# A change to a kernel

A Trainium2 kernel in Tile for eight cores. Each change is traced through the code before it is run; then its result is given, and at the end why.

## The inputs

From the reference program:

~~~python
kernel_name = 'mk_xattn_ffn_d1_seqx_r4_c97a85'
~~~

The reference program's inputs, by name, type and shape, before any split over the cores:

~~~text
x: bfloat16 [8, 512, 256]
ctx_1024: bfloat16 [8, 512, 256]
L0_xattn_w_igate: bfloat16 [4, 768]
L0_xattn_b_igate: bfloat16 [4]
L0_xattn_w_fgate: bfloat16 [4, 768]
L0_xattn_b_fgate: bfloat16 [4]
L0_xattn_ln_weight: bfloat16 [256]
L0_ffn_w_gate: bfloat16 [768, 256]
L0_ffn_w_up: bfloat16 [768, 256]
L0_ffn_w_down: bfloat16 [256, 768]
~~~

## The kernel

This version passes the check below.

~~~python
import math
import ml_dtypes
import numpy as np
import concourse.bass as bass
from concourse import mybir
from concourse.libnrt import CoreAddress
from concourse.replica_groups import get_dma_mask_from_physical, logical_to_physical_core_id
ALL = ("core_a", "core_b", "hbm")
GROUPS = [list(range(8))]
NEG = -1.0e30
def input_shard_spec():
    return {
        "x": (ALL, None, None),
        "ctx_1024": (ALL, None, None),
        "L0_ffn_w_gate": (ALL, None),
        "L0_ffn_w_up": (ALL, None),
        "L0_ffn_w_down": (ALL, None),
    }
def _consts():
    eye = np.eye(128, dtype=np.float32)
    tri = np.triu(np.ones((128, 128), np.float32))
    cf = np.concatenate([eye, tri, np.ones((128, 128), np.float32)], axis=1)
    mask = np.where(tri > 0, 0.0, NEG).astype(np.float32)
    cb = np.concatenate([eye, mask], axis=1).astype(ml_dtypes.bfloat16)
    c4 = np.zeros((4, 4 * 128 + 2 * 128 + 2 * 128 + 4 * 128 + 128 + 4), np.float32)
    o = 0
    for h in range(4):
        c4[h, o + h * 128:o + (h + 1) * 128] = -1.0
    o += 512
    for p in range(2):
        c4[2 * p, o + p * 128:o + p * 128 + 64] = -1.0
        c4[2 * p + 1, o + p * 128 + 64:o + p * 128 + 128] = -1.0
        c4[:, o + 256 + p * 128:o + 256 + (p + 1) * 128] = -c4[:, o + p * 128:o + (p + 1) * 128]
    o += 512
    for h in range(4):
        c4[h, o + h * 128:o + (h + 1) * 128] = 1.0
    o += 512
    c4[:, o:o + 128] = -1.0
    o += 128
    c4[:, o:o + 4] = np.eye(4, dtype=np.float32)
    return cf, cb, c4
def kernel(tc, ins, outs):
    nc = tc.nc
    dt = mybir.dt
    f32, bf, i16, u16 = dt.float32, dt.bfloat16, dt.int16, dt.uint16
    OP, AF, AX = mybir.AluOpType, mybir.ActivationFunctionType, mybir.AxisListType
    V, S, G, T = nc.vector, nc.scalar, nc.gpsimd, nc.tensor
    x, ctx = ins["x"], ins["ctx_1024"]
    out = outs[0]
    cf_np, cb_np, c4_np = _consts()
    cf_d = nc.inline_tensor(cf_np, name="const_f32")
    cb_d = nc.inline_tensor(cb_np, name="const_bf16")
    c4_d = nc.inline_tensor(c4_np, name="const_rows")
    pid = nc.sync.partition_id()
    with tc.sbuf_pool(name="sb", bufs=1) as sb, tc.psum_pool(name="ps", bufs=1) as ps, \
            tc.sbuf_pool(name="wk", bufs=2) as wk:
        def tile(shape, dtype, name, pool=sb, **kw):
            return pool.tile(shape, dtype, name=name, **kw)
        def psA(shape, dtype=f32, name="psa"):
            return ps.tile(shape, dtype, name=name, tag="A", bufs=2)
        def psB(shape, dtype=f32, name="psb"):
            return ps.tile(shape, dtype, name=name, tag="B", bufs=2)
        def psC(shape, dtype=f32, name="psc"):
            return ps.tile(shape, dtype, name=name, tag="C", bufs=1)
        def psY(shape, dtype=f32, name="psy"):
            return ps.tile(shape, dtype, name=name, tag="Y", bufs=1)
        def psH(shape, dtype=f32, name="psh"):
            return ps.tile(shape, dtype, name=name, tag="H", bufs=2)
        S.preload_act_table_set("natural_log_exp_and_others")
        xb = tile([128, 4, 256], bf, "xb")
        cx = tile([128, 4, 256], bf, "cx")
        cfs = tile([128, 384], f32, "cfs")
        cbs = tile([128, 256], bf, "cbs")
        c4s = tile([4, c4_np.shape[1]], f32, "c4s")
        x_v = x[0].rearrange("(c p) d -> p c d", p=128)
        c_v = ctx[0].rearrange("(c p) d -> p c d", p=128)
        nc.sync.dma_start(out=xb[:], in_=x_v)
        nc.scalar.dma_start(out=cx[:], in_=c_v)
        nc.gpsimd.dma_start(out=cbs[:], in_=cb_d[:])
        nc.sync.dma_start(out=cfs[:], in_=cf_d[:])
        nc.scalar.dma_start(out=c4s[:], in_=c4_d[:])
        wif = tile([8, 768], bf, "wif")
        nc.gpsimd.dma_start(out=wif[0:4, :], in_=ins["L0_xattn_w_igate"][:, :])
        nc.gpsimd.dma_start(out=wif[4:8, :], in_=ins["L0_xattn_w_fgate"][:, :])
        brow = tile([1, 8], bf, "brow")
        nc.sync.dma_start(out=brow[:, 0:4], in_=ins["L0_xattn_b_igate"][:].unsqueeze(0))
        nc.sync.dma_start(out=brow[:, 4:8], in_=ins["L0_xattn_b_fgate"][:].unsqueeze(0))
        lnw = tile([128, 256], bf, "lnw")
        nc.scalar.dma_start(out=lnw[:], in_=ins["L0_xattn_ln_weight"][:].unsqueeze(0).to_broadcast([128, 256]))
        wgu = tile([96, 2, 256], bf, "wgu")
        nc.sync.dma_start(out=wgu[:, 0, :], in_=ins["L0_ffn_w_gate"][:, :])
        nc.scalar.dma_start(out=wgu[:, 1, :], in_=ins["L0_ffn_w_up"][:, :])
        wd = tile([32, 768], bf, "wd")
        nc.sync.dma_start(out=wd[:], in_=ins["L0_ffn_w_down"][:, :])
        idf, tri, onef = cfs[:, 0:128], cfs[:, 128:256], cfs[:, 256:384]
        idb, maskb = cbs[:, 0:128], cbs[:, 128:256]
        negsel = c4s[:, 0:512].rearrange("k (h m) -> k h m", h=4)
        negselp = c4s[:, 512:768].rearrange("k (h m) -> k h m", h=2)
        selp = c4s[:, 768:1024].rearrange("k (h m) -> k h m", h=2)
        selc = c4s[:, 1024:1536]
        negone4 = c4s[:, 1536:1664]
        eye4 = c4s[:, 1664:1668]
        oneb = tile([1, 128], bf, "oneb")
        V.memset(oneb[:], 1.0)
        big4 = tile([4, 512], f32, "big4")
        G.memset(big4[:], -3.0e38)
        sbd = tile([128, 3, 2, 130], bf, "sbd")
        G.memset(sbd[:], 0.0)
        kTz = tile([128, 4, 512], bf, "kTz")
        G.memset(kTz[:], 0.0)
        cc = tile([128, 4], f32, "cc")
        V.memset(cc[:, 0:1], 1e-5)
        V.memset(cc[:, 1:2], math.log(8.0))
        V.memset(cc[:, 2:3], math.sqrt(64e-5) * 8e-6)
        st = tile([128, 4, 6], f32, "st")
        mv = tile([128, 4, 2], f32, "mv")
        for c in range(4):
            V.bn_stats(out=st[:, c, :], in_=xb[:, c, :])
        for c in range(4):
            V.bn_aggr(out=mv[:, c, :], in_=st[:, c, :])
        rstd = tile([128, 4], f32, "rstd")
        S.activation(rstd[:], mv[:, :, 1], AF.Ln, bias=cc[:, 0:1])
        S.activation(rstd[:], rstd[:], AF.Exp, scale=-0.5)
        q = tile([128, 4, 256], bf, "q")
        for c in range(4):
            V.tensor_scalar(q[:, c, :], xb[:, c, :], mv[:, c, 0:1], rstd[:, c:c + 1], OP.subtract, OP.mult)
        kps = psA([128, 2, 512], bf, "kps")
        for c in range(4):
            for k in range(2):
                T.transpose(kps[:, k, c * 128:(c + 1) * 128], cx[:, c, k * 128:(k + 1) * 128], idb)
        kT = tile([128, 2, 512], bf, "kT")
        S.copy(kT[:], kps[:])
        for k in range(2):
            for e in range(2):
                r = slice(e * 64, e * 64 + 64)
                G.tensor_copy(kTz[r, 2 * k + e, :], kT[r, k, :])
        wps = psA([128, 6, 8], bf, "wps")
        for k in range(6):
            T.transpose(wps[:, k, :], wif[:, k * 128:(k + 1) * 128], idb[0:8, 0:8])
        wT = tile([128, 6, 8], bf, "wT")
        V.tensor_copy(wT[:], wps[:])
        qps = psB([128, 2, 512], bf, "qps")
        for c in range(4):
            for k in range(2):
                T.transpose(qps[:, k, c * 128:(c + 1) * 128], q[:, c, k * 128:(k + 1) * 128], idb)
        qT = tile([128, 2, 512], bf, "qT")
        V.tensor_copy(qT[:, 0, :], qps[:, 0, :])
        S.copy(qT[:, 1, :], qps[:, 1, :])
        gp = psA([128, 4, 8], f32, "gp")
        for c in range(4):
            T.matmul(gp[:, c, :], lhsT=oneb[:], rhs=brow[:], start=(c == 0), stop=False)
        for c in range(4):
            cs = slice(c * 128, (c + 1) * 128)
            for k in range(4):
                T.matmul(gp[:, c, :], lhsT=kT[:, k % 2, cs], rhs=wT[:, 2 + k, :], start=False, stop=False)
        for c in range(4):
            cs = slice(c * 128, (c + 1) * 128)
            for k in range(2):
                T.matmul(gp[:, c, :], lhsT=qT[:, k, cs], rhs=wT[:, k, :], start=False, stop=(c == 3 and k == 1))
        ea = tile([128, 4, 4], f32, "ea")
        S.activation(ea[:], gp[:, :, 4:8], AF.Abs)
        S.activation(ea[:], ea[:], AF.Exp, scale=-1.0)
        S.activation(ea[:], ea[:], AF.Ln, bias=1.0)
        lf = tile([128, 4, 4], f32, "lf")
        V.tensor_scalar(lf[:], gp[:, :, 4:8], 0.0, None, OP.min)
        ig = tile([128, 4, 4], f32, "ig")
        V.tensor_copy(ig[:], gp[:, :, 0:4])
        V.tensor_tensor(lf[:], lf[:], ea[:], OP.subtract)
        pp = psA([128, 4, 4], f32, "pp")
        T.matmul(pp[:], lhsT=tri, rhs=lf[:].rearrange("p c h -> p (c h)"), start=True, stop=False)
        for c in range(3):
            for c2 in range(c + 1, 4):
                T.matmul(pp[:, c2, :], lhsT=onef, rhs=lf[:, c, :], start=False, stop=(c == 2))
        ac = tile([128, 4, 4], f32, "ac")
        V.tensor_tensor(ac[:], ig[:], pp[:], OP.subtract)
        pc = tile([128, 4, 4], f32, "pc")
        S.copy(pc[:], pp[:])
        ar_p = psA([4, 512], f32, "arp")
        for c in range(4):
            T.transpose(ar_p[:, c * 128:(c + 1) * 128], ac[:, c, :], idf)
        m = tile([4, 512], f32, "m")
        V.tensor_tensor_scan(m[:], ar_p[:], big4[:], -3.0e38, OP.max, OP.max)
        arow = tile([4, 512], f32, "arow")
        S.copy(arow[:], ar_p[:])
        mc_p = psA([128, 4, 4], f32, "mcp")
        for c in range(4):
            T.transpose(mc_p[:, c, :], m[:, c * 128:(c + 1) * 128], idf[0:4, 0:4])
        en = tile([128, 4, 4], f32, "en")
        V.tensor_tensor(en[:], pc[:], mc_p[:], OP.add)
        S.activation(en[:], en[:], AF.Exp, scale=-1.0, bias=cc[:, 1:2])
        rm = tile([4, 3, 4], f32, "rm")
        mr = m[:, 127:511:128]
        V.tensor_tensor(rm[:], mr.unsqueeze(2).to_broadcast([4, 3, 4]),
                        eye4.unsqueeze(1).to_broadcast([4, 3, 4]), OP.mult)
        rb = psA([128, 3, 4], f32, "rb")
        T.matmul(rb[:], lhsT=negone4, rhs=rm[:].rearrange("k i h -> k (i h)"), start=True, stop=True)
        wl = tile([128, 6, 4], f32, "wl")
        pairs = [(i, j) for i in range(1, 4) for j in range(i)]
        for i in range(1, 4):
            o = i * (i - 1) // 2
            V.tensor_tensor(wl[:, o:o + i, :], ac[:, 0:i, :],
                            rb[:, i - 1:i, :].to_broadcast([128, i, 4]), OP.add)
        S.activation(wl[:], wl[:], AF.Exp)
        kw = tile([128, 6, 4, 64], bf, "kw")
        for i in range(1, 4):
            o = i * (i - 1) // 2
            eng = V if i < 3 else G
            for j in range(i):
                eng.tensor_tensor(kw[:, o + j, :, :], cx[:, j, :].rearrange("p (h d) -> p h d", h=4),
                                  wl[:, o + j, :].unsqueeze(2).to_broadcast([128, 4, 64]), OP.mult)
        va = tile([128, 4, 4, 65], bf, "va")
        G.memset(va[:], 1.0)
        vm = tile([128, 16], f32, "vm")
        V.tensor_reduce(vm[:], cx[:].rearrange("p c (h d) -> p (c h) d", h=4), AX.X, OP.add)
        V.tensor_scalar(vm[:], vm[:], 1.0 / 64, None, OP.mult)
        vmv = vm[:].rearrange("p (c h) -> p c h", c=4)
        for c in range(4):
            G.tensor_tensor(va[:, c, :, 0:64], cx[:, c, :].rearrange("p (h d) -> p h d", h=4),
                            vmv[:, c, :].unsqueeze(2).to_broadcast([128, 4, 64]), OP.subtract)
        rt = tile([128, 2, 384], bf, "rt")
        for p in range(2):
            rp = psB([128, 384], f32, "rtp")
            T.matmul(rp[:], lhsT=negselp[:, p, :], rhs=m[:, 128:512], start=True, stop=False)
            T.matmul(rp[:].rearrange("p (i s) -> p i s", i=3), lhsT=selp[:, p, :],
                     rhs=mr.unsqueeze(2).to_broadcast([4, 3, 128]), start=False, stop=True)
            S.activation(rt[:, p, :], rp[:], AF.Exp)
        qs = tile([128, 2, 384], bf, "qs")
        V.tensor_tensor(qs[:], qT[:, :, 128:512], rt[:], OP.mult)
        for i in range(1, 4):
            sp = psA([128, 2, 130], f32, "sp")
            o = i * (i - 1) // 2
            for p in range(2):
                for j in range(i):
                    T.matmul(sp[:, p, :],
                             lhsT=kw[:, o + j, 2 * p:2 * p + 2, :].rearrange("p h d -> p (h d)"),
                             rhs=va[:, j, 2 * p:2 * p + 2, :].rearrange("p h d -> p (h d)"),
                             start=(p == 0 and j == 0), stop=(p == 1 and j == i - 1))
            S.copy(sbd[0:64, i - 1, :, 0:65], sp[0:64, :, 0:65])
            V.tensor_copy(sbd[64:128, i - 1, :, 65:130], sp[64:128, :, 65:130])
        sh = tile([128, 576], bf, "sh")
        def quant_w(w, nb, parts, nm):
            wv = w.rearrange("p (b e) -> p b e", e=32)
            am = tile([parts, nb], f32, "am" + nm)
            V.tensor_reduce(am[:], wv, AX.X, OP.max, apply_absolute_value=True)
            sc = tile([parts, nb], f32, "sc" + nm)
            V.tensor_scalar(sc[:], am[:], 1.0 / 7.0, 1e-12, OP.mult, OP.max)
            iv = tile([parts, nb], f32, "iv" + nm)
            V.reciprocal(iv[:], sc[:])
            qi = tile([parts, nb, 32], i16, "qi" + nm)
            V.tensor_tensor(qi[:], wv, iv[:].unsqueeze(2).to_broadcast([parts, nb, 32]), OP.mult)
            qb = tile([parts, nb, 32], bf, "qb" + nm)
            V.tensor_scalar(qb[:], qi[:], -8.0, 7.0, OP.max, OP.min)
            dq = tile([parts, nb, 32], bf, "dq" + nm)
            G.tensor_tensor(dq[:], qb[:], sc[:].unsqueeze(2).to_broadcast([parts, nb, 32]), OP.mult)
            return dq[:].rearrange("p b e -> p (b e)")
        dgu = quant_w(wgu[:].rearrange("p a b -> p (a b)"), 16, 96, "g")
        ddn = quant_w(wd[:], 24, 32, "d")
        gps = psA([128, 4, 96], bf, "gps")
        for a in range(4):
            T.transpose(gps[:, a, :], dgu[:, a * 128:(a + 1) * 128], idb[0:96, 0:96])
        S.copy(sh[:, 0:384], gps[:].rearrange("p a b -> p (a b)"))
        dps = psA([128, 6, 32], bf, "dps")
        ddv = ddn.rearrange("o (r c i) -> o c r i", r=8, c=6)
        ddt = tile([32, 6, 128], bf, "ddt")
        V.tensor_copy(ddt[:].rearrange("o c (r i) -> o c r i", r=8), ddv)
        for a in range(6):
            T.transpose(dps[:, a, :], ddt[:, a, :], idb[0:32, 0:32])
        S.copy(sh[:, 384:576], dps[:].rearrange("p a b -> p (a b)"))
        wall = tile([128, 8, 576], bf, "wall")
        with tc.collective(replica_groups=GROUPS, shared_outs=[wall[:]], sems=1) as col:
            inc = col.remote_dma_broadcast_einops(wall[:], sh[:], remote_sem=col.sems[0], repeat="R p c -> S p R c")
            col.wait_inc(col.sems[0], inc, acquire=[wall[:]])
        wgt = tile([128, 4, 6, 8, 16], bf, "wgt")
        wv_ = wall[:, :, 0:384].rearrange("p r (a c i) -> p a c r i", a=4, c=6)
        for a in range(4):
            for ic in range(6):
                G.tensor_copy(wgt[:, a, ic, :, :], wv_[:, a, ic, :, :])
        w1 = tile([128, 256], f32, "w1")
        V.tensor_scalar(w1[:], lnw[:], 1.0, None, OP.add)
        x1 = tile([128, 4, 256], f32, "x1")
        hT = [psH([128, 512], f32, f"hT{k}") for k in range(2)]
        hm = tile([128, 4], f32, "hm")
        for c in range(4):
            cs = slice(c * 128, (c + 1) * 128)
            lg = psB([128, 4, 128], f32, "lg")
            T.matmul(lg[:], lhsT=idb, rhs=maskb.unsqueeze(1).to_broadcast([128, 4, 128]), start=True, stop=False)
            for h in range(4):
                T.matmul(lg[:, h, :], lhsT=negsel[:, h, :], rhs=m[:, cs], start=False, stop=False)
            T.matmul(lg[:].rearrange("p h s -> p (h s)"), lhsT=arow[:, cs], rhs=selc, start=False, stop=True)
            qk = psC([128, 4, 128], f32, "qk")
            for h in range(4):
                T.matmul(qk[:, h, :], lhsT=kTz[:, h, cs], rhs=qT[:, h // 2, cs], start=(h == 0), stop=(h == 3))
            ex = tile([128, 4, 128], bf, "ex", wk)
            S.activation(ex[:], lg[:], AF.Exp)
            ct = tile([128, 4, 128], bf, "ct", wk)
            V.tensor_tensor(ct[:], ex[:], qk[:], OP.mult)
            y = psY([128, 4, 65], f32, "y")
            for h in range(4):
                T.matmul(y[:, h, :], lhsT=ct[:, h, :], rhs=va[:, c, h, :], start=(h == 0), stop=(c == 0 and h == 3))
            if c:
                for p in range(2):
                    T.matmul(y[:, 2 * p:2 * p + 2, :].rearrange("p h d -> p (h d)"),
                             lhsT=qs[:, p, (c - 1) * 128:c * 128], rhs=sbd[:, c - 1, p, :],
                             start=False, stop=(p == 1))
            ysq = tile([128, 4, 64], f32, "ysq", wk)
            S.activation(ysq[:], y[:, :, 0:64], AF.Square)
            nn = tile([128, 4], f32, "nn", wk)
            S.activation(nn[:], y[:, :, 64], AF.Abs)
            V.tensor_tensor(nn[:], nn[:], en[:, c, :], OP.max)
            S.activation(nn[:], nn[:], AF.Square, scale=math.sqrt(64e-5), bias=cc[:, 2:3])
            vs = tile([128, 4], f32, "vs", wk)
            V.tensor_reduce(vs[:], ysq[:], AX.X, OP.add)
            V.tensor_tensor(vs[:], vs[:], nn[:], OP.add)
            S.activation(vs[:], vs[:], AF.Ln, scale=1.0 / 64)
            S.activation(vs[:], vs[:], AF.Exp, scale=-0.5)
            yn = tile([128, 4, 64], f32, "yn", wk)
            V.tensor_tensor(yn[:], y[:, :, 0:64], vs[:].unsqueeze(2).to_broadcast([128, 4, 64]), OP.mult)
            ynf = yn[:].rearrange("p h d -> p (h d)")
            G.tensor_tensor(ynf, ynf, w1[:], OP.mult)
            G.tensor_tensor(x1[:, c, :], ynf, xb[:, c, :], OP.add)
            s2 = tile([128, 6], f32, "s2", wk)
            m2 = tile([128, 2], f32, "m2", wk)
            V.bn_stats(out=s2[:], in_=x1[:, c, :])
            V.bn_aggr(out=m2[:], in_=s2[:])
            r2 = tile([128, 1], f32, "r2", wk)
            S.activation(r2[:], m2[:, 1:2], AF.Ln, bias=cc[:, 0:1])
            S.activation(r2[:], r2[:], AF.Exp, scale=-0.5)
            hx = tile([128, 256], f32, "hx", wk)
            V.tensor_scalar(hx[:], x1[:, c, :], m2[:, 0:1], r2[:], OP.subtract, OP.mult)
            V.tensor_reduce(hm[:, c:c + 1], hx[:], AX.X, OP.max, apply_absolute_value=True)
            for k in range(2):
                T.transpose(hT[k][:, cs], hx[:, k * 128:(k + 1) * 128], idf)
        def gmax(parts, nm):
            loc = tile([128, 1], f32, "loc" + nm)
            V.tensor_reduce(loc[:], parts, AX.X, OP.max)
            tp = psA([1, 128], f32, "tp" + nm)
            T.transpose(tp[:], loc[:], idf)
            l1 = tile([1, 1], f32, "l1" + nm)
            V.tensor_reduce(l1[:], tp[:], AX.X, OP.max)
            ev = tile([1, 8], f32, "ev" + nm)
            with tc.collective(replica_groups=GROUPS, shared_outs=[ev[:]], sems=1) as col:
                inc = col.remote_dma_broadcast_einops(ev[:], l1[:], remote_sem=col.sems[0], repeat="R p c -> S p (R c)")
                col.wait_inc(col.sems[0], inc, acquire=[ev[:]])
            bp = psA([128, 8], f32, "bp" + nm)
            T.matmul(bp[:], lhsT=onef[0:1, :], rhs=ev[:], start=True, stop=True)
            g = tile([128, 1], f32, "g" + nm)
            V.tensor_reduce(g[:], bp[:], AX.X, OP.max)
            return g
        def scales(g, nm, fold=1.0, div=None):
            s_ = tile([128, 1], f32, "s" + nm)
            V.tensor_scalar(s_[:], g[:], 1.0 / 32767.0, 1e-12, OP.mult, OP.max)
            i_ = tile([128, 1], f32, "i" + nm)
            V.reciprocal(i_[:], s_[:])
            return s_, i_
        gx = gmax(hm[:], "x")
        sx, ix = scales(gx, "x")
        xi = tile([128, 2, 512], i16, "xi")
        xq = tile([128, 2, 512], bf, "xq")
        S.activation(xi[:, 0, :], hT[0][:], AF.Copy, scale=ix[:])
        V.tensor_scalar(xi[:, 1, :], hT[1][:], ix[:], None, OP.mult)
        for k in range(2):
            V.tensor_scalar(xq[:, k, :], xi[:, k, :], sx[:], None, OP.mult)
        gf = tile([128, 6, 512], f32, "gf")
        uf = tile([128, 6, 512], f32, "uf")
        gm = tile([128, 6], f32, "gm")
        um = tile([128, 6], f32, "um")
        ring = [psB, psB, psC, psY, psH, psH]
        n = 0
        for mat, dst, mx in ((0, gf, gm), (1, uf, um)):
            for ic in range(6):
                pt = ring[n % 6]([128, 512], f32, f"gu{mat}{ic}")
                n += 1
                for k in range(2):
                    T.matmul(pt[:], lhsT=wgt[:, mat * 2 + k, ic, :, :].rearrange("p r i -> p (r i)"), rhs=xq[:, k, :], start=(k == 0), stop=(k == 1))
                S.copy(dst[:, ic, :], pt[:])
                V.tensor_reduce(mx[:, ic:ic + 1], pt[:], AX.X, OP.max, apply_absolute_value=True)
        gg = gmax(gm[:], "g")
        sg, igv = scales(gg, "g")
        gu = gmax(um[:], "u")
        su, iuv = scales(gu, "u")
        hsg = tile([128, 1], f32, "hsg")
        V.tensor_scalar(hsg[:], sg[:], 0.5, None, OP.mult)
        gq = tile([128, 6, 512], i16, "gq")
        th = tile([128, 6, 512], f32, "th")
        sq = tile([128, 6, 512], u16, "sq")
        pf = tile([128, 6, 512], f32, "pf")
        uq = tile([128, 6, 512], i16, "uq")
        pm = tile([128, 6], f32, "pm")
        for ic in range(6):
            G.tensor_scalar(gq[:, ic, :], gf[:, ic, :], igv[:], 1.0, OP.mult, OP.mult)
            S.activation(th[:, ic, :], gq[:, ic, :], AF.Tanh, scale=hsg[:])
            V.tensor_scalar(sq[:, ic, :], th[:, ic, :], 32768.0, 32768.0, OP.mult, OP.add)
            V.tensor_tensor(pf[:, ic, :], gq[:, ic, :], sq[:, ic, :], OP.mult)
            V.tensor_reduce(pm[:, ic:ic + 1], pf[:, ic, :], AX.X, OP.max, apply_absolute_value=True)
            S.activation(uq[:, ic, :], uf[:, ic, :], AF.Copy, scale=iuv[:])
        gp_ = gmax(pm[:], "p")
        f1 = tile([128, 1], f32, "f1")
        V.tensor_scalar(f1[:], sg[:], 1.0 / 65536.0, None, OP.mult)
        gpr = tile([128, 1], f32, "gpr")
        V.tensor_tensor(gpr[:], gp_[:], f1[:], OP.mult)
        sp_, ip_ = scales(gpr, "p")
        cp = tile([128, 1], f32, "cp")
        V.tensor_tensor(cp[:], ip_[:], f1[:], OP.mult)
        pq = tile([128, 6, 512], i16, "pq")
        of = tile([128, 6, 512], f32, "of")
        om = tile([128, 6], f32, "om")
        for ic in range(6):
            S.activation(pq[:, ic, :], pf[:, ic, :], AF.Copy, scale=cp[:])
            V.tensor_tensor(of[:, ic, :], pq[:, ic, :], uq[:, ic, :], OP.mult)
            V.tensor_reduce(om[:, ic:ic + 1], of[:, ic, :], AX.X, OP.max, apply_absolute_value=True)
        go = gmax(om[:], "o")
        f2 = tile([128, 1], f32, "f2")
        V.tensor_tensor(f2[:], sp_[:], su[:], OP.mult)
        gor = tile([128, 1], f32, "gor")
        V.tensor_tensor(gor[:], go[:], f2[:], OP.mult)
        so, io = scales(gor, "o")
        co = tile([128, 1], f32, "co")
        V.tensor_tensor(co[:], io[:], f2[:], OP.mult)
        oi = tile([128, 6, 512], i16, "oi")
        oq = tile([128, 6, 512], bf, "oq")
        for ic in range(6):
            V.tensor_scalar(oi[:, ic, :], of[:, ic, :], co[:], None, OP.mult)
            S.activation(oq[:, ic, :], oi[:, ic, :], AF.Copy)
        ob = [tile([128, 256], bf, f"ob{c}") for c in range(4)]
        every = [tile([128, 8, 256], bf, f"every{c}") for c in range(4)]
        ring2 = [psB, psB, psC, psY]
        for c in range(4):
            pt = ring2[c]([128, 256], f32, f"dn{c}")
            for ic in range(6):
                T.matmul(pt[:], lhsT=oq[:, ic, c * 128:(c + 1) * 128],
                         rhs=wall[:, :, 384 + ic * 32:384 + (ic + 1) * 32],
                         start=(ic == 0), stop=(ic == 5))
            V.scalar_tensor_tensor(ob[c][:], pt[:], so[:], x1[:, c, :], OP.mult, OP.add)
        with tc.collective(replica_groups=GROUPS, shared_outs=[e[:] for e in every], sems=4) as col:
            for arm in tc.SwitchCoreId([mybir.EngineType.Pool], n=128):
                rank = arm.logical % 8
                base = arm.logical - rank
                root = logical_to_physical_core_id(base, 0)
                if rank:
                    peer = CoreAddress.from_physical(root)
                    mask = get_dma_mask_from_physical(logical_to_physical_core_id(arm.logical, 0), root)
                    for c in range(4):
                        col.remote_dma(every[c][:, rank], ob[c][:], remote_sem=col.sems[c], pid=peer.pnc,
                                       routing_id=peer.rid, dma_engine_mask=mask)
                else:
                    tot = sum(bin(get_dma_mask_from_physical(logical_to_physical_core_id(base + r, 0), root)).count("1")
                              for r in range(1, 8))
                    col.wait_entry_barrier(synchronizes=[e[:] for e in every])
                    for c in range(4):
                        col.wait_inc(col.sems[c], tot, acquire=[every[c][:]])
        out_v = out.rearrange("r (c p) d -> c p r d", p=128)
        with tc.If(pid == 0):
            for c in range(4):
                nc.sync.dma_start(out=out_v[c, :, 0, :], in_=ob[c][:])
                nc.sync.dma_start(out=out_v[c, :, 1:8, :], in_=every[c][:, 1:8, :])
~~~

## The check

Each version is built for the chip and then run in the instruction-level simulator with its race detector on. The run must end, and the outputs must be finite and agree with the reference within bounds. A version can fail by a data race, a semaphore race, a deadlock, NaN or inf, wrong values, a read of memory that it has not written, or a refusal by the build. The simulator fills memory that was never written with NaN and refuses most reads of bytes that still belong to an earlier tile. Tile gives a tile its slot at its first write; tiles of one tag take their slots in the order in which the code first writes them, while other ready work may be reordered; a deadlock over slots is found when the kernel is built. The race detector takes semaphore waits and drains, with what follows from them, as order. Queue order serves between TensorE's matmuls and transposes, except in the row-tile case below; on another engine it does not order a compute instruction's write after an earlier compute instruction's read, whatever the distance. It also counts as data races, when nothing orders them, two engines on one PSUM bank and 32-partition quadrant, reads included; two matmuls from different row tiles of one tiling mode into one bank and quadrant; and two Pool instructions in which different Q7 cores both read or both write the same 16 partitions, the cores being counted from each operand's start partition. A wait on an engine's compute instruction covers its earlier compute instructions. Most reads of SBUF or PSUM bytes last written under another tensor's name are refused, padding included.

## Change 1, to the kernel above

~~~diff
--- before.py
+++ after.py
@@ -8,12 +8,11 @@
 ALL = ("core_a", "core_b", "hbm")
 GROUPS = [list(range(8))]
 NEG = -1.0e30
+SLOT = [1, 2, 3, 5, 6, 7]
 def input_shard_spec():
     return {
         "x": (ALL, None, None),
         "ctx_1024": (ALL, None, None),
-        "L0_ffn_w_gate": (ALL, None),
-        "L0_ffn_w_up": (ALL, None),
         "L0_ffn_w_down": (ALL, None),
     }
 def _consts():
@@ -87,9 +86,10 @@
         nc.sync.dma_start(out=brow[:, 4:8], in_=ins["L0_xattn_b_fgate"][:].unsqueeze(0))
         lnw = tile([128, 256], bf, "lnw")
         nc.scalar.dma_start(out=lnw[:], in_=ins["L0_xattn_ln_weight"][:].unsqueeze(0).to_broadcast([128, 256]))
-        wgu = tile([96, 2, 256], bf, "wgu")
-        nc.sync.dma_start(out=wgu[:, 0, :], in_=ins["L0_ffn_w_gate"][:, :])
-        nc.scalar.dma_start(out=wgu[:, 1, :], in_=ins["L0_ffn_w_up"][:, :])
+        wgu = tile([128, 2, 256], bf, "wgu")
+        row = (pid * 6 // 8) * 128
+        nc.sync.dma_start(out=wgu[:, 0, :], in_=ins["L0_ffn_w_gate"][bass.ds(row, 128), :])
+        nc.sync.dma_start(out=wgu[:, 1, :], in_=ins["L0_ffn_w_up"][bass.ds(row, 128), :])
         wd = tile([32, 768], bf, "wd")
         nc.sync.dma_start(out=wd[:], in_=ins["L0_ffn_w_down"][:, :])
         idf, tri, onef = cfs[:, 0:128], cfs[:, 128:256], cfs[:, 256:384]
@@ -237,7 +237,7 @@
                              start=(p == 0 and j == 0), stop=(p == 1 and j == i - 1))
             S.copy(sbd[0:64, i - 1, :, 0:65], sp[0:64, :, 0:65])
             V.tensor_copy(sbd[64:128, i - 1, :, 65:130], sp[64:128, :, 65:130])
-        sh = tile([128, 576], bf, "sh")
+        sh = tile([128, 704], bf, "sh")
         def quant_w(w, nb, parts, nm):
             wv = w.rearrange("p (b e) -> p b e", e=32)
             am = tile([parts, nb], f32, "am" + nm)
@@ -253,28 +253,20 @@
             dq = tile([parts, nb, 32], bf, "dq" + nm)
             G.tensor_tensor(dq[:], qb[:], sc[:].unsqueeze(2).to_broadcast([parts, nb, 32]), OP.mult)
             return dq[:].rearrange("p b e -> p (b e)")
-        dgu = quant_w(wgu[:].rearrange("p a b -> p (a b)"), 16, 96, "g")
+        dgu = quant_w(wgu[:].rearrange("p a b -> p (a b)"), 16, 128, "g")
         ddn = quant_w(wd[:], 24, 32, "d")
-        gps = psA([128, 4, 96], bf, "gps")
+        gps = psA([128, 4, 128], bf, "gps")
         for a in range(4):
-            T.transpose(gps[:, a, :], dgu[:, a * 128:(a + 1) * 128], idb[0:96, 0:96])
-        S.copy(sh[:, 0:384], gps[:].rearrange("p a b -> p (a b)"))
+            T.transpose(gps[:, a, :], dgu[:, a * 128:(a + 1) * 128], idb)
+        S.copy(sh[:, 0:512], gps[:].rearrange("p a b -> p (a b)"))
         dps = psA([128, 6, 32], bf, "dps")
-        ddv = ddn.rearrange("o (r c i) -> o c r i", r=8, c=6)
-        ddt = tile([32, 6, 128], bf, "ddt")
-        V.tensor_copy(ddt[:].rearrange("o c (r i) -> o c r i", r=8), ddv)
         for a in range(6):
-            T.transpose(dps[:, a, :], ddt[:, a, :], idb[0:32, 0:32])
-        S.copy(sh[:, 384:576], dps[:].rearrange("p a b -> p (a b)"))
-        wall = tile([128, 8, 576], bf, "wall")
+            T.transpose(dps[:, a, :], ddn[:, a * 128:(a + 1) * 128], idb[0:32, 0:32])
+        S.copy(sh[:, 512:704], dps[:].rearrange("p a b -> p (a b)"))
+        wall = tile([128, 8, 704], bf, "wall")
         with tc.collective(replica_groups=GROUPS, shared_outs=[wall[:]], sems=1) as col:
             inc = col.remote_dma_broadcast_einops(wall[:], sh[:], remote_sem=col.sems[0], repeat="R p c -> S p R c")
             col.wait_inc(col.sems[0], inc, acquire=[wall[:]])
-        wgt = tile([128, 4, 6, 8, 16], bf, "wgt")
-        wv_ = wall[:, :, 0:384].rearrange("p r (a c i) -> p a c r i", a=4, c=6)
-        for a in range(4):
-            for ic in range(6):
-                G.tensor_copy(wgt[:, a, ic, :, :], wv_[:, a, ic, :, :])
         w1 = tile([128, 256], f32, "w1")
         V.tensor_scalar(w1[:], lnw[:], 1.0, None, OP.add)
         x1 = tile([128, 4, 256], f32, "x1")
@@ -330,30 +322,29 @@
             V.tensor_reduce(hm[:, c:c + 1], hx[:], AX.X, OP.max, apply_absolute_value=True)
             for k in range(2):
                 T.transpose(hT[k][:, cs], hx[:, k * 128:(k + 1) * 128], idf)
-        def gmax(parts, nm):
+        def gm_local(parts, nm):
             loc = tile([128, 1], f32, "loc" + nm)
             V.tensor_reduce(loc[:], parts, AX.X, OP.max)
-            tp = psA([1, 128], f32, "tp" + nm)
-            T.transpose(tp[:], loc[:], idf)
-            l1 = tile([1, 1], f32, "l1" + nm)
+            tp = psA([128, 128], f32, "tp" + nm)
+            T.matmul(tp[:], lhsT=loc[:].to_broadcast([128, 128]), rhs=idf, start=True, stop=True)
+            return tp
+        def gm_send(tp, nm):
+            l1 = tile([128, 1], f32, "l1" + nm)
             V.tensor_reduce(l1[:], tp[:], AX.X, OP.max)
-            ev = tile([1, 8], f32, "ev" + nm)
+            ev = tile([128, 8], f32, "ev" + nm)
             with tc.collective(replica_groups=GROUPS, shared_outs=[ev[:]], sems=1) as col:
                 inc = col.remote_dma_broadcast_einops(ev[:], l1[:], remote_sem=col.sems[0], repeat="R p c -> S p (R c)")
                 col.wait_inc(col.sems[0], inc, acquire=[ev[:]])
-            bp = psA([128, 8], f32, "bp" + nm)
-            T.matmul(bp[:], lhsT=onef[0:1, :], rhs=ev[:], start=True, stop=True)
-            g = tile([128, 1], f32, "g" + nm)
-            V.tensor_reduce(g[:], bp[:], AX.X, OP.max)
-            return g
-        def scales(g, nm, fold=1.0, div=None):
-            s_ = tile([128, 1], f32, "s" + nm)
-            V.tensor_scalar(s_[:], g[:], 1.0 / 32767.0, 1e-12, OP.mult, OP.max)
-            i_ = tile([128, 1], f32, "i" + nm)
+            return ev
+        def gm_scale(ev, nm, floor):
+            jk = tile([128, 8], f32, "jk" + nm)
+            s_ = tile([128, 1], f32, "scl" + nm)
+            V.tensor_scalar(jk[:], ev[:], 1.0 / 32767.0, floor, OP.mult, OP.max)
+            V.tensor_reduce(s_[:], jk[:], AX.X, OP.max)
+            i_ = tile([128, 1], f32, "inv" + nm)
             V.reciprocal(i_[:], s_[:])
             return s_, i_
-        gx = gmax(hm[:], "x")
-        sx, ix = scales(gx, "x")
+        sx, ix = gm_scale(gm_send(gm_local(hm[:], "x"), "x"), "x", 1e-12)
         xi = tile([128, 2, 512], i16, "xi")
         xq = tile([128, 2, 512], bf, "xq")
         S.activation(xi[:, 0, :], hT[0][:], AF.Copy, scale=ix[:])
@@ -365,19 +356,22 @@
         gm = tile([128, 6], f32, "gm")
         um = tile([128, 6], f32, "um")
         ring = [psB, psB, psC, psY, psH, psH]
-        n = 0
-        for mat, dst, mx in ((0, gf, gm), (1, uf, um)):
-            for ic in range(6):
-                pt = ring[n % 6]([128, 512], f32, f"gu{mat}{ic}")
-                n += 1
-                for k in range(2):
-                    T.matmul(pt[:], lhsT=wgt[:, mat * 2 + k, ic, :, :].rearrange("p r i -> p (r i)"), rhs=xq[:, k, :], start=(k == 0), stop=(k == 1))
-                S.copy(dst[:, ic, :], pt[:])
-                V.tensor_reduce(mx[:, ic:ic + 1], pt[:], AX.X, OP.max, apply_absolute_value=True)
-        gg = gmax(gm[:], "g")
-        sg, igv = scales(gg, "g")
-        gu = gmax(um[:], "u")
-        su, iuv = scales(gu, "u")
+        def proj(mat, ic, dst, mx):
+            pt = ring[ic]([128, 512], f32, f"gu{mat}{ic}")
+            for k in range(2):
+                T.matmul(pt[:], lhsT=wall[:, SLOT[ic], (mat * 2 + k) * 128:(mat * 2 + k + 1) * 128], rhs=xq[:, k, :],
+                         start=(k == 0), stop=(k == 1))
+            S.copy(dst[:, ic, :], pt[:])
+            V.tensor_reduce(mx[:, ic:ic + 1], pt[:], AX.X, OP.max, apply_absolute_value=True)
+        for ic in range(6):
+            proj(0, ic, gf, gm)
+        tpg = gm_local(gm[:], "g")
+        proj(1, 0, uf, um)
+        evg = gm_send(tpg, "g")
+        proj(1, 1, uf, um)
+        proj(1, 2, uf, um)
+        proj(1, 3, uf, um)
+        sg, igv = gm_scale(evg, "g", 1e-12)
         hsg = tile([128, 1], f32, "hsg")
         V.tensor_scalar(hsg[:], sg[:], 0.5, None, OP.mult)
         gq = tile([128, 6, 512], i16, "gq")
@@ -385,51 +379,105 @@
         sq = tile([128, 6, 512], u16, "sq")
         pf = tile([128, 6, 512], f32, "pf")
         uq = tile([128, 6, 512], i16, "uq")
+        uqa = tile([128, 6, 512], i16, "uqa")
         pm = tile([128, 6], f32, "pm")
+        proj(1, 4, uf, um)
+        proj(1, 5, uf, um)
+        tpu = gm_local(um[:], "u")
+        def f_gq(ic):
+            if ic == 0:
+                S.activation(gq[:, ic, :], gf[:, ic, :], AF.Copy, scale=igv[:])
+            else:
+                G.tensor_scalar(gq[:, ic, :], gf[:, ic, :], igv[:], 1.0, OP.mult, OP.mult)
+        def f_sq(ic):
+            (G if 0 < ic < 5 else V).tensor_scalar(sq[:, ic, :], th[:, ic, :], 32768.0, 32768.0, OP.mult, OP.add)
+        def f_pf(ic):
+            V.tensor_tensor(pf[:, ic, :], gq[:, ic, :], sq[:, ic, :], OP.mult)
+        def f_pm(ic):
+            V.tensor_reduce(pm[:, ic:ic + 1], pf[:, ic, :], AX.X, OP.max, apply_absolute_value=True)
+        def f_uqa(ic):
+            S.activation(uqa[:, ic, :], uf[:, ic, :], AF.Abs, scale=iuv[:])
+        f_gq(0)
+        f_gq(1)
+        f_gq(2)
+        S.activation(th[:, 0, :], gq[:, 0, :], AF.Tanh, scale=hsg[:])
+        S.activation(th[:, 1, :], gq[:, 1, :], AF.Tanh, scale=hsg[:])
+        f_sq(0)
+        evu = gm_send(tpu, "u")
+        f_pf(0)
+        f_sq(1)
+        f_gq(3)
+        S.activation(th[:, 2, :], gq[:, 2, :], AF.Tanh, scale=hsg[:])
+        f_pm(0)
+        f_pf(1)
+        f_sq(2)
+        f_gq(4)
+        S.activation(th[:, 3, :], gq[:, 3, :], AF.Tanh, scale=hsg[:])
+        su, iuv = gm_scale(evu, "u", 1e-12)
+        f_pm(1)
+        f_pf(2)
+        f_sq(3)
+        f_gq(5)
+        f_uqa(0)
+        S.activation(th[:, 4, :], gq[:, 4, :], AF.Tanh, scale=hsg[:])
+        f_pm(2)
+        f_pf(3)
+        f_sq(4)
+        f_uqa(1)
+        S.activation(th[:, 5, :], gq[:, 5, :], AF.Tanh, scale=hsg[:])
+        f_pm(3)
+        f_sq(5)
+        f_pf(4)
+        f_pm(4)
+        f_pf(5)
+        f_pm(5)
+        for ic in range(2, 6):
+            f_uqa(ic)
+        tpp = gm_local(pm[:], "p")
+        f1 = tile([128, 1], f32, "f1")
+        G.tensor_scalar(f1[:], sg[:], 1.0 / 65536.0, 0.0, OP.mult, OP.add)
+        e1 = tile([128, 1], f32, "e1")
+        V.tensor_scalar(e1[:], f1[:], 1e12, None, OP.mult)
+        V.reciprocal(e1[:], e1[:])
+        evp = gm_send(tpp, "p")
         for ic in range(6):
-            G.tensor_scalar(gq[:, ic, :], gf[:, ic, :], igv[:], 1.0, OP.mult, OP.mult)
-            S.activation(th[:, ic, :], gq[:, ic, :], AF.Tanh, scale=hsg[:])
-            V.tensor_scalar(sq[:, ic, :], th[:, ic, :], 32768.0, 32768.0, OP.mult, OP.add)
-            V.tensor_tensor(pf[:, ic, :], gq[:, ic, :], sq[:, ic, :], OP.mult)
-            V.tensor_reduce(pm[:, ic:ic + 1], pf[:, ic, :], AX.X, OP.max, apply_absolute_value=True)
-            S.activation(uq[:, ic, :], uf[:, ic, :], AF.Copy, scale=iuv[:])
-        gp_ = gmax(pm[:], "p")
-        f1 = tile([128, 1], f32, "f1")
-        V.tensor_scalar(f1[:], sg[:], 1.0 / 65536.0, None, OP.mult)
-        gpr = tile([128, 1], f32, "gpr")
-        V.tensor_tensor(gpr[:], gp_[:], f1[:], OP.mult)
-        sp_, ip_ = scales(gpr, "p")
-        cp = tile([128, 1], f32, "cp")
-        V.tensor_tensor(cp[:], ip_[:], f1[:], OP.mult)
+            V.tensor_scalar(uq[:, ic, :], uf[:, ic, :], iuv[:], None, OP.mult)
+        sp_, cp = gm_scale(evp, "p", e1[:])
         pq = tile([128, 6, 512], i16, "pq")
-        of = tile([128, 6, 512], f32, "of")
+        pqa = tile([128, 6, 512], i16, "pqa")
+        jo = tile([128, 512], bf, "jo")
         om = tile([128, 6], f32, "om")
         for ic in range(6):
-            S.activation(pq[:, ic, :], pf[:, ic, :], AF.Copy, scale=cp[:])
-            V.tensor_tensor(of[:, ic, :], pq[:, ic, :], uq[:, ic, :], OP.mult)
-            V.tensor_reduce(om[:, ic:ic + 1], of[:, ic, :], AX.X, OP.max, apply_absolute_value=True)
-        go = gmax(om[:], "o")
+            S.activation(pqa[:, ic, :], pf[:, ic, :], AF.Abs, scale=cp[:])
+            G.tensor_scalar(pq[:, ic, :], pf[:, ic, :], cp[:], 1.0, OP.mult, OP.mult)
+            V.tensor_tensor_reduce(jo[:], pqa[:, ic, :], uqa[:, ic, :], 1.0, 0.0, OP.mult, OP.max, om[:, ic:ic + 1])
+        tpo = gm_local(om[:], "o")
         f2 = tile([128, 1], f32, "f2")
-        V.tensor_tensor(f2[:], sp_[:], su[:], OP.mult)
-        gor = tile([128, 1], f32, "gor")
-        V.tensor_tensor(gor[:], go[:], f2[:], OP.mult)
-        so, io = scales(gor, "o")
-        co = tile([128, 1], f32, "co")
-        V.tensor_tensor(co[:], io[:], f2[:], OP.mult)
+        V.scalar_tensor_tensor(f2[:], sp_[:], f1[:], su[:], OP.mult, OP.mult)
+        e2 = tile([128, 1], f32, "e2")
+        V.tensor_scalar(e2[:], f2[:], 1e12, None, OP.mult)
+        V.reciprocal(e2[:], e2[:])
+        s_o, co = gm_scale(gm_send(tpo, "o"), "o", e2[:])
+        so = tile([128, 1], f32, "so")
+        V.tensor_tensor(so[:], s_o[:], f2[:], OP.mult)
         oi = tile([128, 6, 512], i16, "oi")
         oq = tile([128, 6, 512], bf, "oq")
-        for ic in range(6):
-            V.tensor_scalar(oi[:, ic, :], of[:, ic, :], co[:], None, OP.mult)
-            S.activation(oq[:, ic, :], oi[:, ic, :], AF.Copy)
         ob = [tile([128, 256], bf, f"ob{c}") for c in range(4)]
         every = [tile([128, 8, 256], bf, f"every{c}") for c in range(4)]
         ring2 = [psB, psB, psC, psY]
-        for c in range(4):
+        def quant_o(c):
+            cs = slice(c * 128, (c + 1) * 128)
+            V.scalar_tensor_tensor(oi[:, :, cs], pq[:, :, cs], co[:], uq[:, :, cs], OP.mult, OP.mult)
+            S.copy(oq[:, :, cs], oi[:, :, cs])
+        quant_o(0)
+        for c in range(4):
+            cs = slice(c * 128, (c + 1) * 128)
             pt = ring2[c]([128, 256], f32, f"dn{c}")
             for ic in range(6):
-                T.matmul(pt[:], lhsT=oq[:, ic, c * 128:(c + 1) * 128],
-                         rhs=wall[:, :, 384 + ic * 32:384 + (ic + 1) * 32],
+                T.matmul(pt[:], lhsT=oq[:, ic, cs], rhs=wall[:, :, 512 + ic * 32:512 + (ic + 1) * 32],
                          start=(ic == 0), stop=(ic == 5))
+            if c < 3:
+                quant_o(c + 1)
             V.scalar_tensor_tensor(ob[c][:], pt[:], so[:], x1[:, c, :], OP.mult, OP.add)
         with tc.collective(replica_groups=GROUPS, shared_outs=[e[:] for e in every], sems=4) as col:
             for arm in tc.SwitchCoreId([mybir.EngineType.Pool], n=128):
@@ -452,4 +500,5 @@
         with tc.If(pid == 0):
             for c in range(4):
                 nc.sync.dma_start(out=out_v[c, :, 0, :], in_=ob[c][:])
+            for c in range(4):
                 nc.sync.dma_start(out=out_v[c, :, 1:8, :], in_=every[c][:, 1:8, :])
~~~

### Trace

1. Hunks in order.
 - `SLOT` is added; gate and up leave `input_shard_spec`.
 - `wgu` becomes [128, 2, 256], loaded at a runtime `row`, both loads on sync.
 - `sh` grows to 704 columns.
 - The gate/up transposes become 128 wide. `ddt` goes, and the down transposes read `ddn` directly. `wall` becomes [128, 8, 704]. `wgt` and its Pool copies go.
 - `gmax`/`scales` become `gm_local`, `gm_send` and `gm_scale`; `tp` is [128,128] on tag A, and `l1`, `ev` span 128 partitions.
 - `proj` reads `wall` through `SLOT`, over tags B, B, C, Y, H, H.
 - The middle section is interleaved over S, V and Pool; `uqa`, `pqa`, `jo`, `e1`, `e2` are new; `of` goes.
 - `quant_o` works per column chunk; the output stores split into two loops.

2. Which rows does each core load? `row = (pid * 6 // 8) * 128` gives quotients for pid 0..7 of 0, 0, 1, 2, 3, 3, 4, 5. `SLOT = [1, 2, 3, 5, 6, 7]` sends block 0 to rank 1, block 1 to rank 2, block 2 to 3, block 3 to 5, block 4 to 6, block 5 to 7. All six match; ranks 0 and 4 hold duplicates. The last row is 640, and 640 + 128 = 768, the full height (8 × 96 formerly). Without a spec entry the tensors are taken as whole, as the unlisted gate weights `L0_xattn_w_igate` are. The register comes from `nc.sync.partition_id()`, and both loads are on `nc.sync`, so it is used on its own engine. How the builder bounds the quotient is not printed.

3. Is the weight layout inside `sh` right? `wgu` flattened puts gate in columns 0..255 and up in 256..511. Transpose a covers columns a*128 onward: a = 0, 1 are gate halves, 2, 3 up halves. `gps` is 4 × 128 bf16 = 1024 bytes, within one bank. `(mat * 2 + k) * 128` selects up, k = 1, as columns 384..511. The partition is the input feature and the column is the output row, which is lhsT's orientation.

4. Does the down matrix still agree with the hidden ordering? Formerly tile ic held f = r*96 + ic*16 + i, so `ddt` permuted. Now tile ic holds rows ic*128..ic*128+127, and `ddn[:, a * 128:(a + 1) * 128]` takes the same contiguous 128. `sh[:, 512:704]` holds 6 × 32 columns, read as `512 + ic * 32` up to 704 at ic = 5. With `sh[:, 0:512]` every column is written before the broadcast. The rhs [128, 8, 32] gives 256 outputs.

5. Does the removal of `wgt` lose a wait? `col.wait_inc(..., acquire=[wall[:]])` stands before `proj`, and `proj` names `wall`, so the dependency follows that tile. The Pool copies were only intermediate readers.

6. What does the new maximum compute? lhsT is `loc` repeated over 128 columns with step 0, K = M = 128, and rhs is `idf`: out[m, n] = loc[n]. Every partition thus holds all 128 local maxima, and the other products are finite times zero. Output is 512 bytes of fp32 in one bank. The reduce gives `l1` on all 128 partitions. The broadcast fills `ev` [128, 8] with one column per rank, so the old `bp` matmul is unnecessary. Each `ev` has its own name, written only by the collective and read after its `wait_inc`.

7. Can the PSUM tags cycle? Tag A: `tpg` first written, then `tpu`, `tpp`, `tpo`; at most two are live, and each is released by the reduce in `gm_send`. Tag B: (0,0), (0,1), (1,0), (1,1), then dn0, dn1. `proj(1, 0)` waits for copy and reduce of (0,0), which depend on nothing later. Tag H: (0,4) waits for the `hT[0]` readers, which `sx, ix` feed before any projection. (1,4) waits for readers of (0,4). No backward edge appears. Two readers, S and V, share each projection bank; Tile serializes same-bank accesses of two engines, and this pair existed in that form.

8. Do the floors keep the values? Formerly s = max(gp*f1/32767, 1e-12) and cp = f1/s. Now `e1` = 1e-12/f1 and sp_ = max(gp/32767, 1e-12/f1) = s/f1; its reciprocal is f1/s. `f2` = sp_*f1*su restores s*su. For o, s_o = so/f2, `co` = f2/so, and `so = s_o*f2`. The maximum over cores after scaling equals scaling after the maximum, since the factor is positive. Could the reciprocal blow up? sg ≥ 1e-12, so f1*1e12 ≥ 1/65536, and f2*1e12 is a product of floored scales, at least about 1e-24*1e12 = 1e-12. Finite in all cases.

9. Are the new operands legal? `jk` takes an immediate and one fp32 pointer [128,1]. Pool operands `gf`, `th`, `pf` are all SBUF, so the ban on Pool and PSUM is kept. `f_sq` writes u16 on Pool for ic 1..4: 32768*tanh + 32768, non-negative, with the same top edge as the V form. Who writes `gq` first? ic 0 is S, ic 1..5 Pool, each before its Tanh in code: `f_gq(3)` precedes th 3, `f_gq(5)` precedes th 5. `f_sq(5)` precedes `f_pf(5)`; `pm` columns 0..5 are all written before `gm_local(pm)`.

10. Does `om` hold the right maximum? `uqa` is filled for 0, 1, then 2..5. `pqa` = |pf*cp| rounded, and |pq|*|uq| = |pq*uq| if rounding is symmetric. `jo` is bf16, but the result used is `om` in fp32. Does the reduction see products before the bf16 store? The accumulator is a separate fp32 output of the Vector datapath; even a rounded maximum would move values by under half a percent of scale. The builder's precision check on this form is not printed. `jo` is rewritten six times by V, within one tile whose write order Tile tracks.

11. `quant_o(0)` writes columns 0..127 of all six blocks; a middle trip, c = 1, reads 128..255 written by `quant_o(1)` in trip 0; c = 3 reads 384..511 from trip 2. (pq*co)*uq differs from (pq*uq)*co only by fp32 rounding. The final stores write disjoint rows, 0 and 1..7.

12. Space: `wgt` (6144), `of` (12288) and `ddt` (1536) go; `wall` +2048, `sh` +256, `uqa` and `pqa` +12288, `jo` +1024. The total falls.

13. All four later collectives run in one code order on every core, and each waits on its own increments; no core-dependent branch separates them. The riskiest new access is `wall[:, SLOT[ic], ...]`, closed by the quotient table against `SLOT` with `acquire=[wall[:]]`. Residual doubt lies with the builder's view of the runtime row and of `tensor_tensor_reduce`. The forecast is a pass.

Verdict before the run: it passes the check (chance of passing: 77 in 100).

### Result

The version passed the check.

## Why change 1 passed

A near version deadlocked:

~~~text
concourse.bass_interp.DeadlockException: Deadlock detected!
Tile so_806 (needed by I-807, InstTensorTensor from kernel.py::462) is waiting for a slot of tag 'so' (without tag= or offset=, a tile's tag is its name) of pool 'sb' (bufs=1); all of that tag's slots are held by so_801.
If the tiles on a line above must be live at the same time, raise bufs= for their tag or give some of them another tag.
Core 0, ins I-829, InstTensorScalarPtr from kernel.py::481 deadlocked waiting for instruction I-807, InstTensorTensor from kernel.py::462 to complete in instruction I-829
[cut]
~~~

From that version to this one:

~~~diff
--- before.py
+++ after.py
@@ -339,8 +339,8 @@
         def gm_scale(ev, nm, floor):
             jk = tile([128, 8], f32, "jk" + nm)
-            s_ = tile([128, 1], f32, "s" + nm)
+            s_ = tile([128, 1], f32, "scl" + nm)
             V.tensor_scalar(jk[:], ev[:], 1.0 / 32767.0, floor, OP.mult, OP.max)
             V.tensor_reduce(s_[:], jk[:], AX.X, OP.max)
-            i_ = tile([128, 1], f32, "i" + nm)
+            i_ = tile([128, 1], f32, "inv" + nm)
             V.reciprocal(i_[:], s_[:])
             return s_, i_
~~~

In the `sb` pool, with `bufs=1`, a tile called without `tag=` takes its name as its tag, as the message says. Two tiles with one name therefore share one slot.

The easiest break is at the end of the scale chain. `s_o, co = gm_scale(gm_send(tpo, "o"), "o", e2[:])` makes a tile inside `gm_scale`. Then `so = tile([128, 1], f32, "so")` is first written by `V.tensor_tensor(so[:], s_o[:], f2[:], OP.mult)`, which also reads the first tile.

In the near version the helper named its tile `"s" + nm`, which with `"o"` is also `so`. The multiply needs the slot for its output, yet `so_801` frees that slot only after the same multiply has read it. The message says this: `so_806`, needed by I-807, InstTensorTensor, waits while `so_801` holds all slots of tag `so`. I-829, which waits for I-807, is likely the final `scalar_tensor_tensor` that reads `so`. The build found the cycle, so no program reached a chip.

Here `"scl" + nm` gives `sclo`, so both tiles can live at once. The original kernel was safe because `so, io = scales(gor, "o")` made its only tile named `so`; no second one was derived from it.

`"inv" + nm` likewise stops `"i" + "g"` from reusing `ig`, the gate tile, already dead by then.

The trace in hindsight. The forecast was right, but the deciding hazard was never met: step 7 asked about slot cycles for the PSUM tags only. No step compared the SBUF names built in `gm_scale` with the name `so`.

Step 13 is false: "All four later collectives" should be five, for the maxima x, g, u, p and o, with the final gather after them.

Step 10 rested on a guess about the accumulator's precision, and steps 2, 10 and 13 left builder checks open. The pass settles for this build that the runtime row and `tensor_tensor_reduce` are accepted and the values stay within bounds. It settles nothing about the chip.

To carry over. When a helper builds tile names from a suffix in a one-slot pool, and a caller now derives a new tile from the returned one, compare every generated name with the caller's names. An equal name makes the new tile's first write wait for its own input's release.
